# PSUM bank ordering between engines: reads in the M fold of the setup, and the tile fold with its evacuation inside the slots

A Trainium2 kernel in raw Bass, reviewed for correctness before it was run.

## The reference

~~~python
import numpy as np
import jax
import jax.numpy as jnp
def _softmax(x, axis=-1):
    return jax.nn.softmax(x, axis=axis)
def _gelu(x):
    return jax.nn.gelu(x, approximate=True)
def _silu(x):
    return jax.nn.silu(x)
def _sigmoid(x):
    return jax.nn.sigmoid(x)
def _layernorm(x, axis=-1, eps=1e-05):
    m = jnp.mean(x, axis=axis, keepdims=True)
    v = jnp.var(x, axis=axis, keepdims=True)
    return (x - m) / jnp.sqrt(v + eps)
def _scatter_add(tgt, idx, src, axis=0):
    return tgt.at[idx].add(src)
def _segment_sum(src, seg, n):
    return jax.ops.segment_sum(src, seg, n)
kernel_name = 'mk_xattn_ffn_d1_seqx_r2_da9967'
def setup_inputs(seed: int=0):
    np.random.seed(seed)
    _w = jnp.asarray
    def _rec_inputs():
        import jax
        import jax.numpy as jnp
        _rk = jax.random.key(seed)
        x = 0.0002279 + 0.9999 * jax.random.normal(jax.random.fold_in(_rk, 1), (16, 1024, 512), jnp.float32)
        _lenS = 1024 - jax.random.randint(jax.random.fold_in(_rk, 7), (16,), 0, max(1, 1024 // 4) + 1, jnp.int32)
        _lenS2 = 64 - jax.random.randint(jax.random.fold_in(_rk, 8), (16,), 0, max(1, 64 // 4) + 1, jnp.int32)
        _ctx_1024P = jax.random.normal(jax.random.fold_in(_rk, 11), (16, 16, 512), jnp.float32)
        _ctx_1024c = jax.random.dirichlet(jax.random.fold_in(_rk, 511), 0.3 * jnp.ones((16,), jnp.float32), (16, 64))
        _ctx_1024t = jnp.einsum('bsk,bkd->bsd', _ctx_1024c, _ctx_1024P)
        _ctx_1024t = _ctx_1024t * jax.lax.rsqrt(jnp.mean(jnp.square(_ctx_1024t)) + 1e-12) * 0.953939
        ctx_1024 = -0.000392918 + 0.999932 * (_ctx_1024t + 0.3 * jax.random.normal(jax.random.fold_in(_rk, 611), (16, 64, 512), jnp.float32))
        fside_Bx16_0 = 0.119436 + 0.907674 * jax.random.normal(jax.random.fold_in(_rk, 12), (16, 16), jnp.float32)
        return (x, ctx_1024, fside_Bx16_0)
    x, ctx_1024, fside_Bx16_0 = _rec_inputs()
    def _L0_xattn_setup():
        import jax, jax.numpy as jnp
        import numpy as np
        DIM = 512
        HEADS = 16
        DIM_HEAD = 64
        INNER = HEADS * DIM_HEAD
        EPS = 1e-05
        def layernorm(x, w, b):
            mu = jnp.mean(x, axis=-1, keepdims=True)
            var = jnp.mean(jnp.square(x - mu), axis=-1, keepdims=True)
            return (x - mu) * jax.lax.rsqrt(var + EPS) * w + b
        key = jax.random.key(seed)
        ks = jax.random.split(key, 9)
        b, n1, n2 = (4, 2048, 128)
        x = jax.random.normal(ks[0], (b, n1, DIM), dtype=jnp.float32)
        latents = jax.random.normal(ks[1], (b, n2, DIM), dtype=jnp.float32)
        shift = jax.random.normal(ks[2], (b, HEADS), dtype=jnp.float32)
        scale = jax.random.normal(ks[3], (b, HEADS), dtype=jnp.float32)
        s = 1.0 / np.sqrt(DIM)
        Wq = jax.random.normal(ks[4], (DIM, INNER), dtype=jnp.float32) * s
        Wkv = jax.random.normal(ks[5], (DIM, 2 * INNER), dtype=jnp.float32) * s
        Wout = jax.random.normal(ks[6], (INNER, DIM), dtype=jnp.float32) * (1.0 / np.sqrt(INNER))
        ln1_w = jnp.ones((DIM,), jnp.float32)
        ln1_b = jnp.zeros((DIM,), jnp.float32)
        ln2_w = jnp.ones((DIM,), jnp.float32)
        ln2_b = jnp.zeros((DIM,), jnp.float32)
        return {'x': x, 'latents': latents, 'shift': shift, 'scale': scale, 'ln1_w': ln1_w, 'ln1_b': ln1_b, 'ln2_w': ln2_w, 'ln2_b': ln2_b, 'Wq': Wq, 'Wkv': Wkv, 'Wout': Wout}
    _L0_xattn_all = _L0_xattn_setup()
    _L0_xattn_in = {k: v for k, v in _L0_xattn_all.items() if k in ('ln1_w', 'ln1_b', 'ln2_w', 'ln2_b', 'Wq', 'Wkv', 'Wout')}
    del _L0_xattn_all
    def _L0_ffn_setup():
        import jax, jax.numpy as jnp
        import numpy as np
        D_MODEL = 512
        key = jax.random.key(seed)
        k_x, k_w, k_a1, k_a2 = jax.random.split(key, 4)
        x = jax.random.normal(k_x, (4, 1024, D_MODEL), dtype=jnp.float32)
        weight = jax.random.normal(k_w, (D_MODEL, D_MODEL), dtype=jnp.float32) * 0.02
        aux_weight1 = jax.random.normal(k_a1, (D_MODEL, D_MODEL), dtype=jnp.float32) * 0.02
        aux_weight2 = jax.random.normal(k_a2, (D_MODEL, D_MODEL), dtype=jnp.float32) * 0.02
        bias = jnp.zeros((D_MODEL,), dtype=jnp.float32)
        return {'x': x, 'weight': weight, 'aux_weight1': aux_weight1, 'aux_weight2': aux_weight2, 'bias': bias}
    _L0_ffn_all = _L0_ffn_setup()
    _L0_ffn_in = {k: v for k, v in _L0_ffn_all.items() if k in ('weight', 'aux_weight1', 'aux_weight2', 'bias')}
    del _L0_ffn_all
    return {'x': x, 'ctx_1024': ctx_1024, 'fside_Bx16_0': fside_Bx16_0, 'L0_xattn_ln1_w': _L0_xattn_in['ln1_w'], 'L0_xattn_ln1_b': _L0_xattn_in['ln1_b'], 'L0_xattn_ln2_w': _L0_xattn_in['ln2_w'], 'L0_xattn_ln2_b': _L0_xattn_in['ln2_b'], 'L0_xattn_Wq': _L0_xattn_in['Wq'], 'L0_xattn_Wkv': _L0_xattn_in['Wkv'], 'L0_xattn_Wout': _L0_xattn_in['Wout'], 'L0_ffn_weight': _L0_ffn_in['weight'], 'L0_ffn_aux_weight1': _L0_ffn_in['aux_weight1'], 'L0_ffn_aux_weight2': _L0_ffn_in['aux_weight2'], 'L0_ffn_bias': _L0_ffn_in['bias']}
def reference(x, ctx_1024, fside_Bx16_0, L0_xattn_ln1_w, L0_xattn_ln1_b, L0_xattn_ln2_w, L0_xattn_ln2_b, L0_xattn_Wq, L0_xattn_Wkv, L0_xattn_Wout, L0_ffn_weight, L0_ffn_aux_weight1, L0_ffn_aux_weight2, L0_ffn_bias):
    import jax
    import jax.numpy as jnp
    def _L0_xattn_ref(x, latents, shift, scale, ln1_w, ln1_b, ln2_w, ln2_b, Wq, Wkv, Wout):
        import jax, jax.numpy as jnp
        import numpy as np
        DIM = 512
        HEADS = 16
        DIM_HEAD = 64
        INNER = HEADS * DIM_HEAD
        EPS = 1e-05
        def layernorm(x, w, b):
            mu = jnp.mean(x, axis=-1, keepdims=True)
            var = jnp.mean(jnp.square(x - mu), axis=-1, keepdims=True)
            return (x - mu) * jax.lax.rsqrt(var + EPS) * w + b
        b = x.shape[0]
        xn = layernorm(x, ln1_w, ln1_b)
        ln = layernorm(latents, ln2_w, ln2_b)
        q = ln @ Wq
        kv = xn @ Wkv
        k, v = jnp.split(kv, 2, axis=-1)
        q = q.reshape(b, -1, HEADS, DIM_HEAD)
        k = k.reshape(b, -1, HEADS, DIM_HEAD)
        v = v.reshape(b, -1, HEADS, DIM_HEAD)
        q = q * (1.0 + scale[:, None, :, None]) + shift[:, None, :, None]
        attn_scale = DIM_HEAD ** (-0.5)
        qk = jnp.einsum('bihd,bjhd->bhij', q.astype(jnp.float32), k.astype(jnp.float32)) * attn_scale
        attn = jax.nn.softmax(qk, axis=-1).astype(v.dtype)
        out = jnp.einsum('bhij,bjhd->bihd', attn, v)
        out = out.reshape(b, -1, INNER)
        return out @ Wout
    def _L0_ffn_ref(x, weight, aux_weight1, aux_weight2, bias):
        import jax, jax.numpy as jnp
        import numpy as np
        D_MODEL = 512
        h = jnp.einsum('btc,cd->btd', x, weight)
        h = jnp.einsum('btc,cd->btd', h, aux_weight1)
        h = jnp.einsum('btc,cd->btd', h, aux_weight2)
        return jnp.tanh(h + bias)
    x = x + _L0_xattn_ref(ctx_1024, _layernorm(x, axis=-1), fside_Bx16_0, fside_Bx16_0, L0_xattn_ln1_w, L0_xattn_ln1_b, L0_xattn_ln2_w, L0_xattn_ln2_b, L0_xattn_Wq, L0_xattn_Wkv, L0_xattn_Wout)
    x = x + _L0_ffn_ref(_layernorm(x, axis=-1), L0_ffn_weight, L0_ffn_aux_weight1, L0_ffn_aux_weight2, L0_ffn_bias)
    return x
_drawn_inputs = setup_inputs
def setup_inputs(seed=0):
    import zlib
    import numpy as np
    out = dict(_drawn_inputs(seed))
    spreads = {'L0_xattn_ln1_w': (1.0, 0.2),
     'L0_xattn_ln1_b': (0.0, 0.1),
     'L0_xattn_ln2_w': (1.0, 0.2),
     'L0_xattn_ln2_b': (0.0, 0.1),
     'L0_ffn_bias': (0.0, 0.1)}
    factors = {}
    for name, (base, spread) in spreads.items():
        noise = np.random.default_rng([zlib.crc32(name.encode()), seed]).standard_normal(out[name].shape)
        drawn = base * np.exp(spread * noise) if base else spread * noise
        out[name] = jnp.asarray(drawn.astype(out[name].dtype))
    for name, factor in factors.items():
        out[name] = (out[name] * factor).astype(out[name].dtype)
    return out
~~~

## The kernel before

This version failed with a data race:

~~~text
PsumBankConflict: PSUM bank conflict (core 0): DVE READ(bank0) and the earlier Activation READ(bank0) both use PSUM bank 0, partitions 0-31, and nothing orders them: the earlier instruction is Activation instruction #96 and engine DVE is only synchronized with Activation instructions through #95. Two engines may not access one 2048-byte PSUM bank within the same 32-partition quadrant at the same time, reads included and whether or not their bytes overlap (here partitions 0-127 on Activation and 0-127 on DVE): the bank is one single-ported RAM per partition and the hardware does not arbitrate. On trn2 the NEFF runs to completion and NRT reports TRAINIUM_NC_ERROR_TYPE_PSUM_COLLISION (NRT_EXEC_COMPLETED_WITH_ERR, code 1004), a colliding read can return corrupted data and a colliding Activation or DVE write is mostly dropped; measured for every pairing of a PE write, an Activation read or write and a DVE read or write in one block, clean across quadrants and across banks. Order the two with a semaphore wait, or put them on different banks. (neuron-cc's scheduler fences such pairs, in a pass concourse does not run; Tile serializes the accesses to each PSUM bank.)
Prior Instruction I-16633 : ACT TensorCopy wait:S[s_kul]>=16 out=[dt.float32@area_set+3072:[[8192, 128], [1, 256]]] in=[dt.float32@bank0_set+128:[[512, 128], [256, 2], [1, 128]]]  update:S[s_m1r0]++1
[cut]
~~~

Parts that the change does not touch are left out, as marked.

~~~python
from contextlib import ExitStack
import numpy as np
import concourse.bass as bass
from concourse import mybir
F32 = mybir.dt.float32
F32R = mybir.dt.float32r
ALU = mybir.AluOpType
ACT = mybir.ActivationFunctionType
AX_XY = mybir.AxisListType.XY
P = 128
BANK = 512
EPS = 1e-5
B, ROWS, D = 16, 1024, 512
CTX, H, DH = 64, 16, 64
INNER = H * DH
PAIRS = H // 2
DC = D // P
TPB = ROWS // P
T = B * TPB
RING = 8
SCALE = DH ** -0.5
assert DH == CTX == P // 2 and D == BANK and INNER == 2 * BANK and TPB == 8 == RING
def build(nc, x, x_turned, ctx_rows, fs_cols, ln1_w, ln1_b, ln2_w, ln2_b, wqT, wkv, wout, ffn_wT, aux1T, aux2,
          ffn_bias, ident_in, out):
    p_scratch = nc.dram_tensor("p_scratch", (2, P, INNER), F32, kind="Internal").ap()
    bias_scratch = nc.dram_tensor("bias_scratch", (B, INNER), F32, kind="Internal").ap()
    x2_scratch = nc.dram_tensor("x2_scratch", (2, P, D), F32, kind="Internal").ap()
    m_scratch = nc.dram_tensor("m_scratch", (B, DC, 2, P, BANK), F32, kind="Internal").ap()
    wst_scratch = nc.dram_tensor("wst_scratch", (PAIRS * DC, P, 2, P), F32, kind="Internal").ap()
    kv_scratch = nc.dram_tensor("kv_scratch", (2, PAIRS, P, B, CTX), F32, kind="Internal").ap()
# ... lines 31 to 33 left out
    with ExitStack() as ctx:
        def sb(name, cols, dt=F32):
            return ctx.enter_context(nc.sbuf_tensor(name, [P, cols], dt))
        def sem(name):
            return ctx.enter_context(nc.semaphore(name))
# ... lines 39 to 50 left out
        with nc.sbuf_tensor("bdk", [P, 8 * D], F32R) as bdk:
            pass
        with nc.sbuf_tensor("stage_more", [P, 4 * D], F32) as stage_more:
# ... lines 54 to 86 left out
        S = [take(INNER) for _ in range(2)]
# ... lines 88 to 90 left out
        banks = [ctx.enter_context(nc.psum_tensor(f"bank{i}", [P, BANK], F32)) for i in range(8)]
# ... lines 92 to 109 left out
        RING_W = 5
# ... lines 111 to 114 left out
        WQ, WO = pairs_of(wqT), pairs_of(wout)
# ... lines 116 to 120 left out
        WK_FIRST = len(chunks)
        chunks += [(wk_v[0, k], M0_hi, M0_lo, k * 1024, "w3") for k in range(4)]
        WQ_FIRST = len(chunks)
        chunks += [(WQ[g], M1_hi, M1_lo, g * 1024, "w3") for g in range(4)]
        chunks += [(WO[g], Wo_hi, Wo_lo, g * 1024, "k") for g in range(4)]
        CHUNKS = len(chunks)
        turn_bank, prod_ps = banks[0:4], banks[4:8]
        CTX_TILES = B * CTX // P
# ... lines 129 to 149 left out
        for n in range(4 * PAIRS):
            pe_steps += [("kv", n)] + ([("turn", {1: 4, 3: 5, 4: 6, 6: 7}[n])] if n in (1, 3, 4, 6) else [])
            pe_steps += [("kb", n - 18)] if n >= 18 else []
            steps += [("kv", n)] + beside.get(n, [])
        pe_steps += [("kb", 14), ("kb", 15)]
# ... lines 155 to 158 left out
        CENTERED = {c: n for n, c in enumerate((4, 5, *range(WQ_FIRST, WQ_FIRST + 4)))}
# ... lines 160 to 168 left out
        def evacuated(step, i):
            if step == "turn":
                cut = lambda y: y.rearrange("p (k r) -> p k r", k=DC)
                return [cut(y[:, :])[:, :, i * P:(i + 1) * P] for y in (N_hi, N_lo)] + [cut(turn_bank[i % 4][:])]
            hi, lo, col = (M1_hi, M1_lo, 2048) if step == "a12" else (W3_hi, W3_lo, 0)
            return [y[:, col + i * D:col + (i + 1) * D] for y in (hi, lo)] + [prod_ps[i][:]]
        sems_of = {"a12": s_a12, "w3": s_w3, "turn": s_turn}
        ctx_t = ctx_rows.rearrange("(n p) d -> n p d", p=P)
        def setup_sp(sp):
# ... lines 178 to 255 left out
            for c in range(16):
                dc, g = m_where(c)
                sp.wait_ge(s_m1r[c % 2], c // 2 + 1)
                sp.dma_start(m_scratch[1, dc, g // 2, :, 2 * (g % 2) * P:2 * (g % 2) * P + 2 * P],
                             m1_part(c)).then_inc(s_m1w[c % 4], 16)
# ... lines 261 to 295 left out
        def setup_act(act):
# ... lines 297 to 300 left out
            for step, i in steps:
                if step == "split":
                    _, hi, _, col, gate = chunks[i]
                    if i in CENTERED:
                        act.wait_ge(s_wc, CENTERED[i] + 1)
                    else:
                        act.wait_ge(s_stage[i % RING_W], 16 * (i // RING_W + 1))
                    if gate == "w3":
# ... lines 309 to 425 left out
        def setup_pe(pe):
            for step, i in pe_steps:
# ... lines 428 to 458 left out
                if step == "kv":
# ... lines 460 to 466 left out
                    if i < 4:
                        pe.wait_ge(s_w3[2], i + 1)
                    else:
                        pe.wait_ge(s_kvo, i - 3)
                    w = (Wo_hi, Wo_lo) if which else (M0_hi, M0_lo)
                    st = lambda y, k: y[:, k * INNER + p * P:k * INNER + (p + 1) * P]
                    mo = lambda y, k: y[:, k * 1024 + half * BANK:k * 1024 + (half + 1) * BANK]
# ... lines 474 to 481 left out
        two = lambda name: [sem(f"{name}{i}") for i in range(2)]
        s_xin = [sem(f"s_xin{i}") for i in range(RING)]
        s_xout = [sem(f"s_xout{i}") for i in range(RING)]
        s_kin, s_vin = sem("s_kin"), sem("s_vin")
        s_xsum1, s_mean1, s_sq1, s_var1, s_rs1 = (sem(n) for n in ("s_xsum1", "s_mean1", "s_sq1", "s_var1", "s_rs1"))
        s_xsum2, s_mean2, s_sq2, s_var2, s_rs2 = (sem(n) for n in ("s_xsum2", "s_mean2", "s_sq2", "s_var2", "s_rs2"))
        s_x2w, s_x2r, s_x2t = sem("s_x2w"), sem("s_x2r"), sem("s_x2t")
        s_xT = sem("s_xT")
        s_xTh, s_xTl = sem("s_xTh"), sem("s_xTl")
        s_x2Th, s_x2Tl = sem("s_x2Th"), sem("s_x2Tl")
        s_sc, s_sb, s_mx, s_sub, s_ex = two("s_sc"), two("s_sb"), two("s_mx"), two("s_sub"), two("s_ex")
        s_sum, s_inv, s_p = two("s_sum"), two("s_inv"), two("s_p")
        s_pw, s_pr = two("s_pw"), two("s_pr")
        s_pt, s_pTh, s_pTl = two("s_pt"), two("s_pTh"), two("s_pTl")
        s_o, s_x2, s_f, s_fb, s_th, s_y = (sem(n) for n in ("s_o", "s_x2", "s_f", "s_fb", "s_th", "s_y"))
        s_m, s_mh, s_ml = (sem(n) for n in ("s_m", "s_mh", "s_ml"))
        s_m1r = two("s_m1r")
        s_m1w = [sem(f"s_m1w{i}") for i in range(4)]
        s_k0in, s_kz, s_k0h, s_k0l, s_wstw = (sem(n) for n in ("s_k0in", "s_kz", "s_k0h", "s_k0l", "s_wstw"))
        s_wst, s_tw_half = two("s_wst"), two("s_tw_half")
        s_mt, s_tev, s_tw = sem("s_mt"), sem("s_tev"), sem("s_tw")
        s_land, s_lh, s_ll = sem("s_land"), sem("s_lh"), sem("s_ll")
        s_n, s_nh, s_nl = sem("s_n"), sem("s_nh"), sem("s_nl")
        s_bin = sem("s_bin")
        s_kh, s_kl = sem("s_kh"), sem("s_kl")
        s_vh, s_vp = sem("s_vh"), sem("s_vp")
        J2 = CTX // 2
        heads = lambda a: a.rearrange("p (h s k j) -> p h k s j", h=2, s=2, j=J2)
        half_of = lambda a, q: a[:, q * BANK:(q + 1) * BANK]
        H2 = H // 2
        def diag(bd, part, half):
            blocks = bd[half * DH:(half + 1) * DH, :].rearrange("p (q c) -> p q c", c=2 * P)
            return blocks[:, :, part * P + half * CTX:part * P + (half + 1) * CTX]
        def bd_cols(bd, p, part, n=1):
            return bd[:, (2 * p + part) * P:(2 * p + part + n) * P]
        def dense(y, half):
            return y[half * DH:(half + 1) * DH, :].rearrange("p (q j) -> p q j", j=CTX)
        def load_x(sp, u, r):
            at_least(sp, s_xout[r], 2 * (u - r) if not isinstance(u, int) else 16 * (u // RING))
            sp.dma_start(xr[r], x_t[bass.ds(u, 1), :, :].rearrange("o p d -> (o p) d")).then_inc(s_xin[r], 16)
        def load_xT(sp, u):
            at_least(sp, s_xTl, u)
            sp.dma_start(xT, xT_t[bass.ds(u, 1), :, :].rearrange("o p c -> (o p) c")).then_inc(s_xT, 16)
        def load_bias(sp, b):
            at_least(sp, s_sb[1], 8 * b)
            if isinstance(b, int) and b == 0:
                sp.wait_ge(s_kbst, 32 * 16)
            sp.dma_start(bias, bias_scratch[bass.ds(b, 1), :].to_broadcast([P, INNER])).then_inc(s_bin, 16)
        def x_loaded(eng, u, r):
            eng.wait_ge(s_xin[r], 2 * (u - r) + 16)
        def load_v(sp, b):
            at_least(sp, s_ll, 8 * b)
            src = kv_scratch[1].rearrange("q p b j -> b p q j")[bass.ds(b, 1)].rearrange("o p q j -> (o p) q j")
            sp.dma_start(land[:].rearrange("p (q j) -> p q j", j=CTX), src).then_inc(s_vin, 16)
        def diag_lo(dve, bd, s_hi, s_done, b):
            dve.wait_ge(s_hi, b + 1)
            for half in range(2):
                last = dve.tensor_tensor(diag(bd, 1, half), dense(land, half), diag(bd, 0, half).bitcast(F32), ALU.subtract)
            last.then_inc(s_done, 1)
        def k0_diag(part, half):
            blocks = bdk[half * DH:(half + 1) * DH, part * 2048:(part + 1) * 2048].rearrange("p (n c) -> p n c", c=P)
            return blocks[:, :, half * CTX:(half + 1) * CTX]
        def k0_dense(half):
            return k0_raw[half * DH:(half + 1) * DH, :].rearrange("p (n j) -> p n j", j=CTX)
        def v_prepare_act(act, b):
            act.wait_ge(s_vin, 16 * b + 16)
            if b == 0:
                act.wait_ge(s_kb, 2 * PAIRS)
            at_least(act, s_n, 8 * b)
            for half in range(2):
                last = act.copy(diag(bdv, 0, half), dense(land, half))
            last.then_inc(s_vh, 1)
        m_where = lambda c: ((c // 2) % 4, 2 * (c // 8) + c % 2)
        in_pairs = lambda a: a.rearrange("p (i a j) -> p i a j", i=2, j=J2)
        def m_ps(c, b):
            return fold_ps[c % 4][:].rearrange("p (i b a j) -> p i b a j", i=2, b=2, j=J2)[:, :, b]
        def m1_part(c):
            return m1_raw[:, (c % 4) * 2 * P:(c % 4 + 1) * 2 * P]
        def m_part(y, c, dt=F32R):
            dc, g = m_where(c)
            cols = half_of(y[:, dc * INNER:(dc + 1) * INNER].bitcast(dt), g // 2)
            return cols.rearrange("p (a k j) -> p k a j", a=4, j=J2)[:, 2 * (g % 2):2 * (g % 2) + 2]
        def m_bank_read(pe, c):
            pe.wait_ge(s_ml, c + 1)
            pe.wait_ge(s_m1r[c % 2], c // 2 + 1)
        def fold_m_pe(pe):
            pe.wait_ge(s_k0l, 1)
            for c in range(16):
                if c >= 4:
                    m_bank_read(pe, c - 4)
                dc, g = m_where(c)
                for i in range(2):
                    p = 2 * g + i
                    st = lambda y: y[:, p * D + dc * P:p * D + (dc + 1) * P]
                    k_of = lambda part: bdk[:, part * 2048 + p * 2 * P:part * 2048 + (p + 1) * 2 * P]
                    ps = fold_ps[c % 4][:, i * 2 * P:(i + 1) * 2 * P]
                    pe.matmul(ps, st(M1_hi), k_of(0), start=True, stop=False)
                    pe.matmul(ps, st(M1_hi), k_of(1), start=False, stop=False)
                    mm = pe.matmul(ps, st(M1_lo), k_of(0), start=False, stop=True)
                mm.then_inc(s_m, 1)
        def m1_read(eng, c, copy):
            if c < 4:
                eng.wait_ge(s_kul, 2 * PAIRS)
            else:
                eng.wait_ge(s_m1w[c % 4], 16 * (c // 4))
            copy(m1_part(c).rearrange("p (i a j) -> p i a j", i=2, j=J2), m_ps(c, 1)).then_inc(s_m1r[c % 2], 1)
        def m0_act(act):
            for c in range(16):
                act.wait_ge(s_m, c + 1)
                act.copy(m_part(M0_hi, c), m_ps(c, 0)).then_inc(s_mh, 1)
                if c % 2 == 0:
                    m1_read(act, c, act.copy)
        def m0_dve(dve):
            for c in range(16):
                dve.wait_ge(s_mh, c + 1)
                dve.tensor_tensor(m_part(M0_lo, c), m_ps(c, 0), m_part(M0_hi, c, F32), ALU.subtract).then_inc(s_ml, 1)
                if c % 2:
                    m1_read(dve, c, dve.tensor_copy)
        GROUPS = ((2, 2), (4, 4), (8, 4), (12, 4))
        tile_at = {}
        for m in range(TPB):
            for i, place in enumerate("ABCD"):
                tile_at[m, place] = 4 * m + i
        for m in range(2 * TPB):
            tile_at[TPB + m, "A"], tile_at[TPB + m, "C"] = 32 + 2 * m, 32 + 2 * m + 1
        for m in range(8 * TPB):
            tile_at[3 * TPB + m, "B"] = 64 + m
        TILES = 4 * 32
        assert sorted(tile_at.values()) == list(range(TILES))
        def first_of_pair(t):
            return [tile_at[t, place] // 4 for place in "AB" if tile_at.get((t, place), 1) % 4 == 0]
        def load_wst(sp, n):
            if n < TILES:
                at_least(sp, s_mt, n - 1)
                sp.dma_start(wst[n % 2][:].bitcast(F32).rearrange("p (h d) -> p h d", h=2), wst_scratch[n % 32]).then_inc(s_wst[n % 2], 16)
        def load_k(sp, kp):
            if kp < TILES // 4:
                b0, nb = GROUPS[kp // 8]
                at_least(sp, s_kl, kp)
                for half in range(2):
                    sp.dma_start(k_raw[half * DH:(half + 1) * DH, 0:2 * nb * CTX].rearrange("e (h c) -> e h c", h=2),
                                 kv_scratch[0, kp % 8, :, b0:b0 + nb, :].rearrange("(h e) b j -> e h (b j)", h=2)).then_inc(s_kin, 16)
        def k_split_hi(act, kp):
            cols = slice(0, 2 * GROUPS[kp // 8][1] * CTX)
            act.wait_ge(s_kin, 32 * kp + 32)
            at_least(act, s_mt, 4 * kp)
            act.copy(k_hi[:, cols], k_raw[:, cols]).then_inc(s_kh, 1)
        def k_split_lo(eng, kp):
            cols = slice(0, 2 * GROUPS[kp // 8][1] * CTX)
            eng.wait_ge(s_kh, kp + 1)
            eng.tensor_tensor(k_lo[:, cols], k_raw[:, cols], k_hi[:, cols].bitcast(F32), ALU.subtract).then_inc(s_kl, 1)
        def tile_bufs(n):
            nb = GROUPS[n // 32][1]
            at = (n % 2) * 2 * P if nb == 2 else 0
            return nb, tile_ps[:, at:at + nb * P], evac[:, at:at + nb * P]
        def tile_pe(pe, n):
            nb, ps, _ = tile_bufs(n)
            pe.wait_ge(s_wst[n % 2], 16 * (n // 2) + 16)
            pe.wait_ge(s_kl, n // 4 + 1)
            at_least(pe, s_tev, n - 1 if nb == 2 else n)
            for h in range(2):
                own = slice(h * nb * CTX, (h + 1) * nb * CTX)
                st = wst[n % 2][:, h * P:(h + 1) * P]
                pe.matmul(ps[:, own], st, k_hi[:, own], start=True, stop=False)
                mm = pe.matmul(ps[:, own], st, k_lo[:, own], start=False, stop=True)
            mm.then_inc(s_mt, 1)
        def tile_evacuate(act, n):
            nb, ps, buf = tile_bufs(n)
            act.wait_ge(s_mt, n + 1)
            if n == 0:
                act.wait_ge(s_kvo, 4 * PAIRS)
            if nb == 2:
                at_least(act, s_tw_half[n % 2], 16 * (n // 2))
            elif n == 32:
                for q in s_tw_half:
                    act.wait_ge(q, 16 * 16)
            else:
                act.wait_ge(s_tw, 16 * (n - 32))
            act.copy(buf.rearrange("p (b h j) -> p h b j", b=nb, h=2), ps.rearrange("p (h b j) -> p h b j", h=2, b=nb)).then_inc(s_tev, 1)
        def tile_store(sp, n):
            nb, _, buf = tile_bufs(n)
            b0, p, dc = GROUPS[n // 32][0], n % 32 // 4, n % 4
            sp.wait_ge(s_tev, n + 1)
            sp.dma_start(m_scratch[b0:b0 + nb, dc, p // 4, :, (p % 4) * P:(p % 4 + 1) * P].rearrange("b d c -> d b c"),
                         buf.rearrange("p (b c) -> p b c", b=nb)).then_inc(s_tw_half[n % 2] if nb == 2 else s_tw, 16)
            load_wst(sp, n + 2)
        def landed_in(t):
            b, m = t // TPB, t % TPB
            if b >= B - 1 or m == 0:
                return []
            return [8 * b + m - 1]
        def load_land(sp, l):
            b, j = l // 8, l % 8
            at_least(sp, s_ll, l)
            if j == 0:
                sp.wait_ge(s_vp, b + 1)
                if b == 0:
                    for q in s_m1w:
                        sp.wait_ge(q, 16 * 4)
                if b + 1 == 2:
                    for q in s_tw_half:
                        sp.wait_ge(q, 16 * 16)
                if b + 1 in (4, 8, 12):
                    sp.wait_ge(s_tw, 16 * 32 * (b + 1) // 4)
            sp.dma_start(land[:], m_scratch[b + 1, j % 4, j // 4]).then_inc(s_land, 16)
        def m_land(y, l):
            b, j = l // 8, l % 8
            return half_of(y[(b + 1) % 2][:, (j % 4) * INNER:(j % 4 + 1) * INNER], j // 4).rearrange("p (a k j) -> p a k j", a=4, k=4)
        land_raw = land[:].rearrange("p (k a j) -> p a k j", a=4, k=4)
        def land_hi(act, l):
            b = l // 8
            act.wait_ge(s_land, 16 * l + 16)
            at_least(act, s_sc[1], 8 * b)
            if l == 0:
                act.wait_ge(s_m, 16)
                act.wait_ge(s_wstw, 16 * 16)
            act.copy(m_land(M_hi, l), land_raw).then_inc(s_lh, 1)
        def land_lo(eng, l):
            eng.wait_ge(s_lh, l + 1)
            eng.tensor_tensor(m_land(M_lo, l), land_raw, m_land(M_hi, l).bitcast(F32), ALU.subtract).then_inc(s_ll, 1)
        def fold_n_pe(pe, b8, ps, free):
            pe.wait_ge(s_vp, b8 // 8 + 1)
            for p in ps:
                if p < 4:
                    free(p)
                else:
                    pe.wait_ge(s_nl, b8 + p - 3)
                mo = lambda y: y[:, p * D:(p + 1) * D]
                passes(pe, fold_ps[p % 4][:], [(bd_cols(bdv, p, 0), bd_cols(bdv, p, 1), mo(Wo_hi), mo(Wo_lo))]).then_inc(s_n, 1)
        def fold_hi(act, b8, cs, produced, done, dst):
            for c in cs:
                act.wait_ge(produced, b8 + c + 1)
                act.copy(dst(c), fold_ps[c % 4][:]).then_inc(done, 1)
        def fold_lo(dve, b8, cs, produced, done, hi, lo):
            for c in cs:
                dve.wait_ge(produced, b8 + c + 1)
                dve.tensor_tensor(lo(c), fold_ps[c % 4][:], hi(c).bitcast(F32), ALU.subtract).then_inc(done, 1)
        n_cols = lambda y, c: y[:, c * D:(c + 1) * D]
        N_fold = (s_nh, s_nl, lambda c: n_cols(N_hi, c), lambda c: n_cols(N_lo, c))
        def layernorm_stats(act, src, st, var, eps, s_sum, s_mean, s_sq, s_var, s_rs, u, mul):
            act.activation(junk_ps[:], src, ACT.Identity, accum_out=st[:, 0:1]).then_inc(s_sum, 1)
            act.wait_ge(s_sum, u + 1)
            act.activation(st[:, 1:2], st[:, 0:1], ACT.Identity, scale=-1.0 / D).then_inc(s_mean, 1)
            act.wait_ge(s_mean, u + 1)
            act.activation(junk_ps[:], src, ACT.Square, bias=st[:, 1:2], accum_out=st[:, 2:3]).then_inc(s_sq, 1)
            act.wait_ge(s_sq, u + 1)
            at_least(act, s_rs, u)
            act.activation(var[:], st[:, 2:3], ACT.Identity, bias=eps[:], scale=mul / D).then_inc(s_var, 1)
        def ln1_stats(act, u, r):
            x_loaded(act, u, r)
            layernorm_stats(act, xr[r], st1, var1, eps1, s_xsum1, s_mean1, s_sq1, s_var1, s_rs1, u, 1.0 + EPS)
        def pow1(pool, u):
            pool.wait_ge(s_var1, u + 1)
            at_least(pool, s_sb[1], u)
            pool.tensor_tensor(rs1[:], var1[:], minus_half[:], ALU.pow).then_inc(s_rs1, 1)
        def xT_split_hi(act, u):
            act.wait_ge(s_xT, 16 * u + 16)
            at_least(act, s_sc[1], u)
            act.copy(xT_hi[:], xT).then_inc(s_xTh, 1)
        def xT_split_lo(eng, u):
            eng.wait_ge(s_xTh, u + 1)
            at_least(eng, s_sc[1], u)
            eng.tensor_tensor(xT_lo[:], xT, xT_hi[:].bitcast(F32), ALU.subtract).then_inc(s_xTl, 1)
        def parts(t, m):
            return dict(scores=t < T, following=t + 1 < T, attn=1 <= t <= T, x2=2 <= t <= T + 1, ffn=t >= 3,
                        fold_n=m == 0 and t < T, more=t + TPB < T, v=m == 0 and 0 < t < T, land=t + TPB < T)
        def ended(t, m):
            return not isinstance(t, int) or t >= 3
        def slot_sp(sp, t, m):
            has = parts(t, m)
            fetch = t + 2 < T
            def store(place):
                if (t, place) in tile_at:
                    tile_store(sp, tile_at[t, place])
            if has["x2"]:
# ... lines 757 to 768 left out
                sp.wait_ge(s_x2w, 16 * (t - 1))
                for a in range(4):
                    src = x2_scratch[m % 2].rearrange("(g r) (a c) -> a r g c", g=4, a=4)[a]
                    dst = x2_moved[a * J2:(a + 1) * J2, :].rearrange("p (g c) -> p g c", g=4)
                    sp.dma_start(dst, src).then_inc(s_x2r, 16)
            store("B")
            if has["scores"]:
                for q in range(2):
                    sp.wait_ge(s_p[q], t + 1)
                    sp.dma_start(p_scratch[m % 2][:, q * BANK:(q + 1) * BANK], half_of(S[m % 2], q)).then_inc(s_pw[q], 16)
                store("C")
                if has["land"] and m == 0:
                    load_land(sp, t)
                if fetch:
                    load_xT(sp, t + 2)
                for q in range(2):
                    sp.wait_ge(s_pw[q], 16 * t + 16)
                    at_least(sp, s_pt[q], t)
                    for a in range(4):
                        src = p_scratch[m % 2].rearrange("(g r) (q a c) -> q a r g c", g=4, q=2, a=4)[q, a]
                        dst = half_of(p_moved, q)[a * J2:(a + 1) * J2, :].rearrange("p (g c) -> p g c", g=4)
                        sp.dma_start(dst, src).then_inc(s_pr[q], 16)
            store("D")
            if has["ffn"]:
                sp.wait_ge(s_y, t - 2)
                r = (m - 3) % RING
                sp.dma_start(out_t[bass.ds(t - 3, 1), :, :].rearrange("o p d -> (o p) d"), xr[r]).then_inc(s_xout[r], 16)
            if fetch:
                load_x(sp, t + 2, (m + 2) % RING)
        def slot_pe(pe, t, m):
            has = parts(t, m)
            first = t == 0
            M_hi_now, M_lo_now = M_hi[t // TPB % 2], M_lo[t // TPB % 2]
            def tile(place):
                if (t, place) in tile_at:
                    tile_pe(pe, tile_at[t, place])
            if has["scores"]:
                pe.wait_ge(s_xTh, t + 1)
                for q in range(2):
                    if first:
                        pe.wait_ge(s_ml, 8 * q + 8)
                        m_bank_read(pe, 12 + q)
                    elif m == 0:
                        pe.wait_ge(s_ll, t - 4 + 4 * q)
                    if m == 1:
                        pe.wait_ge(s_nl, t + 4 + q)
                    at_least(pe, s_sb[q], t)
                    mo = lambda y, k: y[:, k * INNER + q * BANK:k * INNER + (q + 1) * BANK]
                    st = lambda y, k: y[:, k * P:(k + 1) * P]
                    passes(pe, S_ps[q][:], [(st(xT_hi, k), st(xT_lo, k), mo(M_hi_now, k), mo(M_lo_now, k)) for k in range(DC)],
                           (lambda: pe.wait_ge(s_xTl, t + 1)) if q == 0 else None).then_inc(s_sc[q], 1)
            def chain():
                pe.wait_ge(s_x2Th, t - 2)
                at_least(pe, s_fb, t - 3)
                st = lambda y, k: y[:, k * P:(k + 1) * P]
                mo = lambda y, k: y[:, k * D:(k + 1) * D]
                passes(pe, F_ps[:], [(st(x2T_hi, k), st(x2T_lo, k), mo(W3_hi, k), mo(W3_lo, k)) for k in range(DC)],
                       lambda: pe.wait_ge(s_x2Tl, t - 2)).then_inc(s_f, 1)
            tile("A")
            if has["ffn"]:
                chain()
            if has["attn"]:
                at_least(pe, s_x2, t - 1)
                if m == 1:
                    pe.wait_ge(s_nl, t + 7)
            if first:
                fold_n_pe(pe, t, range(4), lambda c: pe.wait_ge(s_sb[c], t + 1) if c < 2 else None)
            for q in range(2):
                ks = range(4 * q, 4 * q + 4)
                tile("BC"[q])
                if has["attn"]:
                    pe.wait_ge(s_pTh[q], t)
                    for k in ks:
                        for mv in (N_hi, N_lo):
                            pe.matmul(O_ps[:], pT_hi[:, k * P:(k + 1) * P], n_cols(mv, k),
                                      start=(k == 0 and mv is N_hi), stop=False)
                if has["attn"]:
                    pe.wait_ge(s_pTl[q], t)
                    for k in ks:
                        mm = pe.matmul(O_ps[:], pT_lo[:, k * P:(k + 1) * P], n_cols(N_hi, k), start=False, stop=(k == 7))
                    if q == 1:
                        mm.then_inc(s_o, 1)
            if has["fold_n"]:
                fold_n_pe(pe, t, range(4 * first, 8), lambda c: pe.wait_ge(s_sb[c], t + 1) if c < 2 else None)
            tile("D")
        def slot_act(act, t, m):
            has = parts(t, m)
            first = t == 0
            def evacuate(place, u=t):
                if (u, place) in tile_at:
                    tile_evacuate(act, tile_at[u, place])
            def exp(q):
                act.wait_ge(s_sub[q], t + 1)
                s = half_of(S[m % 2], q)
                act.activation(s, s, ACT.Exp).then_inc(s_ex[q], 1)
            def pT_hi_part(q):
                at_least(act, s_o, t - 1)
                act.wait_ge(s_pt[q], t)
                act.copy(half_of(pT_hi, q), turned[:]).then_inc(s_pTh[q], 1)
            if has["ffn"]:
                act.wait_ge(s_x2t, t - 2)
                at_least(act, s_f, t - 3)
                act.copy(x2T_hi[:], turned[:]).then_inc(s_x2Th, 1)
            evacuate("D", t - 1)
            for kp in first_of_pair(t):
                k_split_hi(act, kp)
            if has["x2"]:
                act.wait_ge(s_x2, t - 1)
                layernorm_stats(act, xr[(m - 2) % RING], st2, var2, eps2, s_xsum2, s_mean2, s_sq2, s_var2, s_rs2, t - 2, 1.0)
            for l in landed_in(t):
                land_hi(act, l)
            if has["scores"]:
                exp(0)
            if has["attn"]:
                pT_hi_part(0)
            if has["following"]:
                xT_split_hi(act, t + 1)
            evacuate("A")
            if first:
                fold_hi(act, t, range(6), s_n, s_nh, N_fold[2])
            if has["scores"]:
                exp(1)
            if has["attn"]:
                pT_hi_part(1)
            evacuate("B")
            if has["v"]:
                v_prepare_act(act, t // TPB)
            if has["following"]:
                ln1_stats(act, t + 1, (m + 1) % RING)
            evacuate("C")
            if ended(t, m):
                act.wait_ge(s_fb, t - 2)
                act.activation(hid, hid, ACT.Tanh).then_inc(s_th, 1)
            if has["land"] and m == 7:
                land_hi(act, t)
            if has["fold_n"]:
                fold_hi(act, t, range(6 * first, 8), s_n, s_nh, N_fold[2])
        def slot_dve(dve, t, m):
            has = parts(t, m)
            first = t == 0
            r2 = (m - 2) % RING
            def read_scores(q):
                dve.wait_ge(s_sc[q], t + 1)
                if m == 0 and q == 0:
                    dve.wait_ge(s_bin, 2 * t + 16)
                if t == 1 and q == 0:
                    for w in s_m1w:
                        dve.wait_ge(w, 16 * 4)
                dve.wait_ge(s_rs1, t + 1)
                dve.scalar_tensor_tensor(out=half_of(S[m % 2], q), in0=S_ps[q][:], scalar=rs1[:, 0:1],
                                         in1=half_of(bias, q), op0=ALU.mult, op1=ALU.add).then_inc(s_sb[q], 1)
            def maximum(q):
                dve.wait_ge(s_sb[q], t + 1)
                dve.tensor_reduce(row_max[m % 2][:, q * H2:(q + 1) * H2], heads(half_of(S[m % 2], q)), AX_XY,
                                  ALU.max).then_inc(s_mx[q], 1)
            def inverse_sums(q):
                hs = slice(q * H2, (q + 1) * H2)
                dve.wait_ge(s_ex[q], t + 1)
                dve.tensor_reduce(row_sum[m % 2][:, hs], heads(half_of(S[m % 2], q)), AX_XY, ALU.add).then_inc(s_sum[q], 1)
                dve.wait_ge(s_sum[q], t + 1)
                sums = row_sum[m % 2][:, hs].rearrange("p (h k) -> p h k", h=2).unsqueeze(2).to_broadcast([P, 2, 2, 4])
                dve.reciprocal(row_inv[m % 2][:, q * H:(q + 1) * H].rearrange("p (h s k) -> p h s k", h=2, s=2),
                               sums).then_inc(s_inv[q], 1)
            def turn_p(q):
                dve.wait_ge(s_pr[q], 64 * t)
                if q == 0 and has["ffn"]:
                    dve.wait_ge(s_x2Tl, t - 2)
                elif q == 0:
                    at_least(dve, s_pTl[1], t - 1)
                else:
                    dve.wait_ge(s_pTl[0], t)
                blocks = half_of(p_moved, q).rearrange("p (g k j) -> p k g j", g=4, j=J2)
                dve.transpose(turned[:].rearrange("p (k g r) -> p k g r", k=4, g=4), blocks).then_inc(s_pt[q], 1)
            def pT_lo_part(q):
                at_least(dve, s_o, t - 1)
                dve.wait_ge(s_pTh[q], t)
                dve.tensor_tensor(half_of(pT_lo, q), turned[:], half_of(pT_hi, q).bitcast(F32),
                                  ALU.subtract).then_inc(s_pTl[q], 1)
            if has["ffn"]:
                dve.wait_ge(s_x2r, 64 * (t - 2))
                at_least(dve, s_pTl[1], min(t - 1, T) if isinstance(t, int) else t - 1)
                blocks = x2_moved[:].rearrange("p (g k j) -> p k g j", g=4, j=J2)
                dve.transpose(turned[:].rearrange("p (k g r) -> p k g r", k=4, g=4), blocks).then_inc(s_x2t, 1)
            if has["x2"]:
                dve.wait_ge(s_o, t - 1)
                dve.tensor_tensor(xr[r2], O_ps[:], xr[r2], ALU.add).then_inc(s_x2, 1)
            if has["scores"]:
                read_scores(0)
            if has["ffn"]:
                dve.wait_ge(s_x2Th, t - 2)
                at_least(dve, s_f, t - 3)
                dve.tensor_tensor(x2T_lo[:], turned[:], x2T_hi[:].bitcast(F32), ALU.subtract).then_inc(s_x2Tl, 1)
            if has["scores"]:
                maximum(0)
            if has["attn"]:
                turn_p(0)
            if has["scores"]:
                read_scores(1)
            if first:
                fold_lo(dve, t, range(2), *N_fold)
            if has["scores"]:
                maximum(1)
            if first:
                fold_lo(dve, t, range(2, 8), *N_fold)
            if has["attn"]:
                pT_lo_part(0)
                turn_p(1)
            if has["scores"]:
                inverse_sums(0)
            if has["scores"]:
                inverse_sums(1)
            if has["attn"]:
                pT_lo_part(1)
            if has["v"]:
                diag_lo(dve, bdv, s_vh, s_vp, t // TPB)
            if ended(t, m):
                dve.wait_ge(s_f, t - 2)
                at_least(dve, s_y, t - 3)
                dve.wait_ge(s_rs2, t - 2)
                dve.scalar_tensor_tensor(out=hid, in0=F_ps[:], scalar=rs2[:, 0:1], in1=ffn_bias_row[:],
                                         op0=ALU.mult, op1=ALU.add).then_inc(s_fb, 1)
            if has["fold_n"] and not first:
                fold_lo(dve, t, range(8), *N_fold)
        def slot_pool(pool, t, m):
            has = parts(t, m)
            def subtract_maximum(q):
                pool.wait_ge(s_mx[q], t + 1)
                for h in range(2):
                    s = half_of(S[m % 2], q)[:, h * 256:(h + 1) * 256].rearrange("p (s k j) -> p s k j", s=2, j=J2)
                    row = row_max[m % 2][:, q * H2 + 4 * h:q * H2 + 4 * h + 4].unsqueeze(1).unsqueeze(3)
                    last = pool.tensor_tensor(s, s, row.to_broadcast([P, 2, 4, J2]), ALU.subtract)
                last.then_inc(s_sub[q], 1)
            def normalise(q):
# ... lines 1002 to 1063 left out
def kernel(x, ctx_1024, fside_Bx16_0, L0_xattn_ln1_w, L0_xattn_ln1_b, L0_xattn_ln2_w, L0_xattn_ln2_b,
# ... lines 1065 to 1087 left out
    args = [nc.dram_tensor(f"{name}_dram", a.shape, mybir.dt.from_np(a.dtype), kind="ExternalInput").ap()
            for name, a in arrays.items()]
    out = nc.dram_tensor("y_dram", (B, ROWS, D), F32, kind="ExternalOutput").ap()
# ... lines 1091 to 1094 left out
~~~

## The change

The change gives each PSUM bank one user at a time where two engines could meet on it. In the M fold, the Vector engine now waits until the Activation engine has finished its second read of an even-numbered bank before it reads that bank itself. In the tile fold, where two-batch tiles use alternate halves of one bank, TensorE now waits until the previous tile has been evacuated before it writes the next. The evacuation of tile A moves ahead of the xT split on Activation, so that TensorE waits less for it.

~~~diff
--- before.py
+++ after.py
@@ -593,8 +593,10 @@
                     m1_read(act, c, act.copy)
         def m0_dve(dve):
             for c in range(16):
                 dve.wait_ge(s_mh, c + 1)
+                if c % 2 == 0:
+                    dve.wait_ge(s_m1r[0], c // 2 + 1)
                 dve.tensor_tensor(m_part(M0_lo, c), m_ps(c, 0), m_part(M0_hi, c, F32), ALU.subtract).then_inc(s_ml, 1)
                 if c % 2:
                     m1_read(dve, c, dve.tensor_copy)
         GROUPS = ((2, 2), (4, 4), (8, 4), (12, 4))
@@ -637,9 +639,9 @@
         def tile_pe(pe, n):
             nb, ps, _ = tile_bufs(n)
             pe.wait_ge(s_wst[n % 2], 16 * (n // 2) + 16)
             pe.wait_ge(s_kl, n // 4 + 1)
-            at_least(pe, s_tev, n - 1 if nb == 2 else n)
+            at_least(pe, s_tev, n)
             for h in range(2):
                 own = slice(h * nb * CTX, (h + 1) * nb * CTX)
                 st = wst[n % 2][:, h * P:(h + 1) * P]
                 pe.matmul(ps[:, own], st, k_hi[:, own], start=True, stop=False)
@@ -880,11 +882,11 @@
             if has["scores"]:
                 exp(0)
             if has["attn"]:
                 pT_hi_part(0)
+            evacuate("A")
             if has["following"]:
                 xT_split_hi(act, t + 1)
-            evacuate("A")
             if first:
                 fold_hi(act, t, range(6), s_n, s_nh, N_fold[2])
             if has["scores"]:
                 exp(1)
~~~

## The check

The check is the build for the chip, then a run in the instruction-level simulator with its race detector on. The run must end, and the outputs must be finite and agree with the reference within bounds. The ways it can end:

A. it passes
B. a data race: two accesses to the same memory (SBUF, PSUM or DRAM) that nothing orders, a PSUM bank conflict among them
C. a semaphore race: a wait that different increments can meet, or an increment or clear that is not ordered with a wait and can change what the wait sees
D. deadlock or hang: instructions wait on each other for ever, whether the build finds the cycle, the simulator stops, or the run times out
E. NaN or inf turns up in an output or on the way
F. wrong values: finite, but they differ from the reference by more than the check allows
G. a read of memory that was never written or still holds another tile's data, or an access out of bounds
H. the build refuses the kernel: no space, an operand or instruction that the hardware rules do not allow, or a check of the builder such as low-precision accumulation
I. the chip stops the program with an error

## The review, before the run

**M fold banks, `fold_ps[c % 4]`.** For even `c`, ACT reads the bank twice, through `m_ps(c, 0)` and then `m1_read`. DVE now waits for `s_mh >= c + 1` and `s_m1r[0] >= c // 2 + 1`. ACT's k-th even read brings `s_m1r[0]` to k, so the reported pair is ordered. For odd `c`, ACT reads once and DVE does both later reads itself. PE reuse goes through `m_bank_read(pe, c - 4)`, which covers `s_ml` and `s_m1r`. Safe.

**Cycle through the new DVE wait.** ACT's `m1_read(c)` needs store `c - 4`, which needs only earlier reads. This chain runs backwards in `c` and closes nowhere.

**fold_ps handed to slot 0.** Scores wait for `s_ml` and `m_bank_read(pe, 12 + q)`. Before fold N, PE waits for `s_sb[0]`, which DVE raises after all of `m0_dve`. Safe.

**N fold reads.** `fold_lo` receives `s_nh` as `produced`, so DVE reads each bank after ACT. PE reuses a bank after `s_nl >= b8 + p - 3`. Safe as ordering.

**tile_ps.** A two-batch tile takes half of the bank: `at = (n % 2) * 2 * P`. The old wait `n - 1` let PE write one half while ACT read the other. The Trainium skill's PSUM page counts that as a collision even on disjoint columns. `at_least(pe, s_tev, n)` removes the overlap. It also means that tile `n` cannot start until ACT has evacuated tile `n - 1`, so the order of work on both engines has to be traced.

**Slot 0, the place that deserves the least trust.** Here `tile_at[0, "A".."D"]` is 0 to 3, and `first` is true.

PE order in slot 0:
1. scores
2. tile 0
3. `fold_n_pe(pe, t, range(4), ...)`, which brings `s_n` to 4
4. tile 1, needs `s_tev >= 1`
5. tile 2, needs `s_tev >= 2` (before the change, 1)
6. `fold_n_pe(pe, t, range(4 * first, 8), ...)`, which brings `s_n` to 5..8
7. tile 3

ACT order in slot 0:
1. `exp(0)`
2. `evacuate("A")`, which gives `s_tev = 1`
3. `xT_split_hi`
4. `fold_hi(act, t, range(6), s_n, s_nh, ...)`
5. `exp(1)`
6. `evacuate("B")`, which would give `s_tev = 2`

Inside `fold_hi`, `c = 4` waits for `s_n >= 5`. PE raises that only at its step 6, behind tile 2. Tile 2 waits for `s_tev >= 2`, which ACT raises only at its step 6, behind `fold_hi`. PE therefore waits for ACT and ACT for PE.

No other code raises either semaphore: `s_n` comes only from `fold_n_pe`, and `s_tev` only from `tile_evacuate`. DVE then stalls in `fold_lo` at `c = 4`, and SP stalls in the store of tile 1. With the old bound, tile 2 needed only evacuation A, which ACT issues before `fold_hi`, so the cycle was absent. Moving `evacuate("A")` does not help, because B is the evacuation that is needed.

**Later slots with `m == 0`.** `fold_hi` runs as `range(0, 8)` at the end of ACT's slot, after evacuations A, B and C, so this cycle belongs to slot 0 alone.

**Moved evacuation.** `xT_split_hi(t + 1)` now depends on tile A of slot `t`. That could hurt only if Pool put `xT_split_lo` before `k_split_lo`. Pool's order is not shown, so a little doubt remains.

**Shapes, dtypes, numerics.** Only waits and the position of one call changed, so no operand or value differs. An earlier bank conflict is still possible in sections not shown, such as the bank behind `junk_ps`.

Chances: A 3%, B 5%, C 1%, D 88%, E 0.5%, F 1%, G 0.5%, H 0.5%, I 0.5%.

Forecast: D

## The result

The version deadlocked.

~~~text
DeadlockException: Deadlock detected!
simulate(): machine quiescent with 32 timeline(s) still parked — deadlock:
  core 0 I-16700: parked on SemWait { wait: SyncWait { sync_type: semaphore, id: 239, ant_name: Some("s_n"), wait_mode: sem_ge_imm, wait_value: Some(5), wait_reg: None }, receive_overhead_ns: 8 }
  core 0 I-16702: parked on DeviceAcquire { device: Engine { engine: Activation, component: WAIT_STAGE }, role: OTHER, parts: DeviceParts { mask: 65535, mode: 0 } }
  core 0 I-16704: parked on DeviceAcquire { device: Engine { engine: Activation, component: WAIT_STAGE }, role: OTHER, parts: DeviceParts { mask: 65535, mode: 0 } }
  core 0 I-16706: parked on DeviceAcquire { device: Engine { engine: Activation, component: WAIT_STAGE }, role: OTHER, parts: DeviceParts { mask: 65535, mode: 0 } }
  core 0 I-16708: parked on DeviceAcquire { device: Engine { engine: Activation, component: WAIT_STAGE }, role: OTHER, parts: DeviceParts { mask: 65535, mode: 0 } }
  core 0 I-16710: parked on DeviceAcquire { device: Engine { engine: Activation, component: WAIT_STAGE }, role: OTHER, parts: DeviceParts { mask: 65535, mode: 0 } }
  core 0 I-16712: parked on DeviceAcquire { device: Engine { engine: Activation, component: WAIT_STAGE }, role: OTHER, parts: DeviceParts { mask: 65535, mode: 0 } }
  core 0 I-16714: parked on DeviceAcquire { device: Engine { engine: Activation, component: WAIT_STAGE }, role: OTHER, parts: DeviceParts { mask: 65535, mode: 0 } }
  core 0 I-22851: parked on SemWait { wait: SyncWait { sync_type: semaphore, id: 240, ant_name: Some("s_nh"), wait_mode: sem_ge_imm, wait_value: Some(5), wait_reg: None }, receive_overhead_ns: 7 }
  core 0 I-22853: parked on DeviceAcquire { device: Engine { engine: DVE, component: WAIT_STAGE }, role: OTHER, parts: DeviceParts { mask: 65535, mode: 0 } }
  core 0 I-22855: parked on DeviceAcquire { device: Engine { engine: DVE, component: WAIT_STAGE }, role: OTHER, parts: DeviceParts { mask: 65535, mode: 0 } }
  core 0 I-22857: parked on DeviceAcquire { device: Engine { engine: DVE, component: WAIT_STAGE }, role: OTHER, parts: DeviceParts { mask: 65535, mode: 0 } }
  core 0 I-22859: parked on DeviceAcquire { device: Engine { engine: DVE, component: WAIT_STAGE }, role: OTHER, parts: DeviceParts { mask: 65535, mode: 0 } }
  core 0 I-22861: parked on DeviceAcquire { device: Engine { engine: DVE, component: WAIT_STAGE }, role: OTHER, parts: DeviceParts { mask: 65535, mode: 0 } }
  core 0 I-22863: parked on DeviceAcquire { device: Engine { engine: DVE, component: WAIT_STAGE }, role: OTHER, parts: DeviceParts { mask: 65535, mode: 0 } }
[cut]
~~~

## The repair

A later version passed the same check. Against the failing version:

~~~diff
--- before.py
+++ after.py
@@ -597,23 +597,23 @@
                 if c % 2 == 0:
                     dve.wait_ge(s_m1r[0], c // 2 + 1)
                 dve.tensor_tensor(m_part(M0_lo, c), m_ps(c, 0), m_part(M0_hi, c, F32), ALU.subtract).then_inc(s_ml, 1)
                 if c % 2:
                     m1_read(dve, c, dve.tensor_copy)
         GROUPS = ((2, 2), (4, 4), (8, 4), (12, 4))
         tile_at = {}
         for m in range(TPB):
             for i, place in enumerate("ABCD"):
-                tile_at[m, place] = 4 * m + i
+                tile_at[1 + m, place] = 4 * m + i
         for m in range(2 * TPB):
-            tile_at[TPB + m, "A"], tile_at[TPB + m, "C"] = 32 + 2 * m, 32 + 2 * m + 1
+            tile_at[TPB + 1 + m, "A"], tile_at[TPB + 1 + m, "C"] = 32 + 2 * m, 32 + 2 * m + 1
         for m in range(8 * TPB):
-            tile_at[3 * TPB + m, "B"] = 64 + m
+            tile_at[3 * TPB + 1 + m, "B"] = 64 + m
         TILES = 4 * 32
         assert sorted(tile_at.values()) == list(range(TILES))
         def first_of_pair(t):
             return [tile_at[t, place] // 4 for place in "AB" if tile_at.get((t, place), 1) % 4 == 0]
         def load_wst(sp, n):
             if n < TILES:
                 at_least(sp, s_mt, n - 1)
                 sp.dma_start(wst[n % 2][:].bitcast(F32).rearrange("p (h d) -> p h d", h=2), wst_scratch[n % 32]).then_inc(s_wst[n % 2], 16)
         def load_k(sp, kp):
@@ -674,23 +674,25 @@
             return [8 * b + m - 1]
         def load_land(sp, l):
             b, j = l // 8, l % 8
             at_least(sp, s_ll, l)
             if j == 0:
                 sp.wait_ge(s_vp, b + 1)
                 if b == 0:
                     for q in s_m1w:
                         sp.wait_ge(q, 16 * 4)
+            if j % 4 == 0:
+                stored = 16 * (j // 4 + 1)
                 if b + 1 == 2:
                     for q in s_tw_half:
-                        sp.wait_ge(q, 16 * 16)
+                        sp.wait_ge(q, 16 * stored // 2)
                 if b + 1 in (4, 8, 12):
-                    sp.wait_ge(s_tw, 16 * 32 * (b + 1) // 4)
+                    sp.wait_ge(s_tw, 16 * (32 * ((b + 1) // 4 - 1) + stored))
             sp.dma_start(land[:], m_scratch[b + 1, j % 4, j // 4]).then_inc(s_land, 16)
         def m_land(y, l):
             b, j = l // 8, l % 8
             return half_of(y[(b + 1) % 2][:, (j % 4) * INNER:(j % 4 + 1) * INNER], j // 4).rearrange("p (a k j) -> p a k j", a=4, k=4)
         land_raw = land[:].rearrange("p (k a j) -> p a k j", a=4, k=4)
         def land_hi(act, l):
             b = l // 8
             act.wait_ge(s_land, 16 * l + 16)
             at_least(act, s_sc[1], 8 * b)
~~~

## Which parts matter

Each of these was run through the same check:

- only the part of the repair at lines 606 to 610 (from `tile_at[m, place] = 4 * m + i`) of the failing version: deadlocked, as before
- only the part of the repair at lines 683 to 687 (from `if b + 1 == 2:`) of the failing version: deadlocked, as before

## Why

**The fault.** The line is `at_least(pe, s_tev, n)` in `tile_pe`. It makes tile `n` wait until ACT has evacuated tile `n - 1`. The old bound for two-batch tiles was `n - 1`, one evacuation fewer. In slot 0 the stricter bound closes a cycle with the N fold.

**Code order in slot 0.** `tile_at` gives places A to D the tiles 0 to 3, and `first` is true.

- PE: tile 0, then `fold_n_pe` over `range(4)` (`s_n` reaches 4), then tile 1 at B, tile 2 at C, then `fold_n_pe` over `range(4 * first, 8)`.
- ACT: `evacuate("A")`, then `fold_hi(act, t, range(6), s_n, s_nh, N_fold[2])`, then `exp(1)`, and only later `evacuate("B")`.

Tile 1 needs `s_tev >= 1`, which evacuation A supplies. Tile 2 needs `s_tev >= 2`, which only evacuation B supplies, and B lies behind `fold_hi` on ACT. At `c = 4`, `fold_hi` waits for `s_n >= 5`, which only the second `fold_n_pe` supplies, and that lies behind tile 2 on PE.

**The message.** I-16700 waits on `s_n` with value 5, with Activation instructions queued behind it. This is `fold_hi` at `c = 4`. I-22851 waits on `s_nh` with value 5, with DVE instructions behind it. This is `fold_lo` at `c = 4`. DVE there has already brought `s_nl` to 4, so the `s_nl` waits of folds 4 to 7 (1 to 4) are all met. PE is therefore held before the second fold, not inside it. No line of PE's is among those shown, so its wait on `s_tev` is read from the code.

**The repair.** The first part shifts every tile by one slot, as in `tile_at[1 + m, place] = 4 * m + i`. Slot 0 then has no tiles. Of the slots that now hold the two-batch tiles (1 to 8), only slot 8 has an N fold. There `fold_hi` stands at the end of ACT's slot, after evacuations A, B and C.

That part alone still deadlocked. Its message is not shown, but the code gives a reason. Tiles 28 to 31 now fall in slot 8. In SP's slot 8, `load_land(sp, 8)` comes after `store("C")` and before `store("D")`. It has `b + 1 == 2` and waits for `16 * 16 = 256` on both halves of `s_tw_half`. By then the odd half has had the stores of the odd tiles 1 to 29, which is 15 stores or 240. The sixteenth is tile 31, further down SP's own queue, so SP would wait for itself.

The second part lowers the wait at `j = 0` to `16 * 16 // 2 = 128` per half and asks for 256 only at `j = 4`. This is not too weak. Loads with `j < 4` read half 0 of `m_scratch`, and the first 16 tiles of a group write that half through `p // 4`. Alone, this part deadlocked because it leaves the slot 0 cycle in place.

Both parts are needed. Together they cure the deadlock, and the bound on `s_tev` that keeps PE and ACT apart in the bank stays.

**Not settled.** Whether the `s_tw` line is needed was not run separately. By the counts, tile 63 sits at place C of slot 24, and tiles 95 and 127 at place B of slots 56 and 88. Each is stored before that slot's `load_land`, so the old values look satisfiable. That the earlier version had no cycle in slot 0 is also read from the code, because its run stopped on the bank conflict.

## On a chip

It would hang on a chip as well: PE and ACT each wait on a semaphore that only the other's later instructions raise, and PE's matmuls and ACT's instructions run in program order. This rests on the order in the code. The Trainium skill's page on debugging hangs lists unsatisfiable semaphore waits among the causes of a kernel that never returns; no chip run is shown.

## The review in hindsight

The forecast was right, and the named cycle matches the run. The deciding step was writing out PE's and ACT's order in slot 0 and placing "tile 2, needs `s_tev >= 2` (before the change, 1)" against `fold_hi` at `c = 4`, which waits for `s_n >= 5`. The tool shows that wait on ACT, and `s_nh` at 5 on DVE, as the review said of `fold_lo`.

The review also limited the cycle to slot 0, because later N folds on ACT come after evacuations A to C. The repair relies on that. The claim that SP stalls in the store of tile 1 is not confirmed, since the message is cut. The small doubt about the moved `evacuate("A")` did no harm: the passing version keeps the move.

The review did not count the `s_nl` waits of the second `fold_n_pe`, and its cycle did not need them: PE is already held at tile 2, ahead of that fold. The count `s_nl = 4` helps in reading the message, which shows no line of PE's.

## What to carry to other kernels

When a wait is made stricter by one step, write out both engines' instruction order and check that the newly required increment does not stand behind something that waits for the waiter. Do this for the first trip separately where its order differs, as slot 0 does here. When work is then moved to later trips to break a cycle, recount every wait that assumed the old schedule, including waits on the same queue that issues the awaited work: each part of this repair alone still deadlocked.
